# A change to a kernel

A Trainium2 kernel in raw Bass. Each change is traced through the code before it is run; then its result is given, and at the end why.

## The inputs

From the reference program:

~~~python
kernel_name = 'mk_conv_preact_d1_conv_nchw256_r2_e9e849'
_drawn_inputs = setup_inputs
def setup_inputs(seed: int=0):
    np.random.seed(seed)
    _w = jnp.asarray
    def _rec_inputs():
        import jax
        import jax.numpy as jnp
        _gk = jax.random.key(seed)
        x = -8.268e-05 + 0.9999 * jax.random.normal(jax.random.fold_in(_gk, 1), (4, 128, 112, 112), jnp.float32)
        return x
    x = _rec_inputs()
    def _L0_conv_setup():
        import jax, jax.numpy as jnp
        import numpy as np
        WS = 7
        HEADS = 8
        SHIFT = WS // 2
        key = jax.random.key(seed)
        k1, k2, k3 = jax.random.split(key, 3)
        B, C, H, W = (4, 128, 112, 112)
        x = jax.random.normal(k1, (B, C, H, W), dtype=jnp.float32)
        w_qkv = jax.random.normal(k2, (3 * C, C), dtype=jnp.float32) * (1.0 / np.sqrt(C))
        b_qkv = jax.random.normal(k3, (3 * C,), dtype=jnp.float32) * 0.02
        return {'x': x, 'w_qkv': w_qkv, 'b_qkv': b_qkv}
    _L0_conv_all = _L0_conv_setup()
    _L0_conv_in = {k: v for k, v in _L0_conv_all.items() if k in ('w_qkv', 'b_qkv')}
    del _L0_conv_all
    return {'x': x, 'L0_conv_w_qkv': _L0_conv_in['w_qkv'], 'L0_conv_b_qkv': _L0_conv_in['b_qkv']}
def setup_inputs(seed=0):
    import zlib
    import numpy as np
    out = dict(_drawn_inputs(seed))
    spreads = {}
    factors = {}
    for name, (base, spread) in spreads.items():
        noise = np.random.default_rng([zlib.crc32(name.encode()), seed]).standard_normal(out[name].shape)
        drawn = base * np.exp(spread * noise) if base else spread * noise
        out[name] = jnp.asarray(drawn.astype(out[name].dtype))
    for name, factor in factors.items():
        out[name] = (out[name] * factor).astype(out[name].dtype)
    return out
~~~

## The kernel

This version passes the check below. Parts that the changes do not touch are left out, as marked.

~~~python
import numpy as np
import concourse.bass as bass
from concourse import mybir
from contextlib import ExitStack
B, C, H, W = 4, 128, 112, 112
WS, SHIFT, HEADS, GN_GROUPS = 7, 3, 8, 32
HD = C // HEADS
PER = C // GN_GROUPS
EPS = 1e-5
TOK = WS * WS
BANDS = H // WS
NW = W // WS
GW = NW // 2
GT = GW * TOK
HP = HEADS // 2
PC = 2 * HD
QP = TOK + 1
ROWS2 = 2 * QP
PITCH = 64
PAIRS = GW // 2
BAND = WS * W
SLOTS = 2 * BANDS
GROUPS = B * BANDS * 2
STAT = 448
CHUNKS = H * W // STAT
Q_LEN = GW * ROWS2
Q_PAD = 128 - ROWS2
PIECES = 7
NEWTON = 3
X_SCALE, W_SCALE = 2.0, 64.0
R_SCALE = 64.0
def window_attention(nc, x, w_qkv, b_qkv, out):
    f32, f16, bf16, i32 = mybir.dt.float32, mybir.dt.float16, mybir.dt.bfloat16, mybir.dt.int32
    ALU, ACT, AX = mybir.AluOpType, mybir.ActivationFunctionType, mybir.AxisListType
# ... lines 35 to 37 left out
    with ctx:
        def sb(name, shape, dt=f32):
            return ctx.enter_context(nc.sbuf_tensor(name, shape, dt))
        def sem(name):
            return ctx.enter_context(nc.semaphore(name))
# ... lines 43 to 48 left out
        q_masks = sb("q_masks", [C, 2, 2 * Q_LEN + Q_PAD], f16)
        neg_max = sb("neg_max", [ROWS2, 2, HP, GW])
        neg_halves = sb("neg_halves", [ROWS2, HP, 32], bf16)
        neg_rows = sb("neg_rows", [C, ROWS2], bf16)
# ... lines 53 to 85 left out
        exp_scale = sb("exp_scale", [C, 1])
# ... lines 87 to 90 left out
        g_sum, g_var, rs, rs_t = (sb(n, [C, 8]) for n in ("g_sum", "g_var", "rs", "rs_t"))
        half_bits = sb("half_bits", [C, 8], i32)
        agg = sb("agg", [C, 2])
        mean_c, rstd_c = sb("mean_c", [C, 32]), sb("rstd_c", [C, 32])
        shift_c = sb("shift_c", [C, 1])
        psum = ctx.enter_context(nc.psum_tensor("psum", [128, 8, 512], f32))
        ROW_BANKS, COL_BANKS, OUT_BANKS = slice(0, 2), slice(2, 4), slice(6, 8)
        NEG_BANK, SUM_BANK, QK_BANK, V_BANK, INV_BANK = 0, 3, 4, 5, 5
        PLACE = [w // 2 + PAIRS * (w % 2) for w in range(GW)]
        SPARE_SUM = slice(PAIRS * ROWS2, PAIRS * ROWS2 + TOK)
        SPARE = slice(PAIRS * ROWS2, (PAIRS + 1) * ROWS2)
        loaded0 = [sem(f"loaded_first_{n}") for n in range(PIECES)]
        loaded = [None] + [sem(f"loaded_image_{b}") for b in range(1, B)]
        w_loaded, stored = sem("w_loaded"), sem("stored")
        consts, sized, fitted = sem("consts"), sem("sized"), sem("fitted")
        line_loaded, line_ready = sem("line_loaded"), sem("line_ready")
# ... lines 107 to 109 left out
        stats_done, norm_ready = sem("stats_done"), sem("norm_ready")
        waited, waited_sp, waited_pe = sem("waited"), sem("waited_sp"), sem("waited_pe")
        xn_ready, x_high, x_split = sem("xn_ready"), sem("x_high"), sem("x_split")
        k_mm, q_mm, v_mm = sem("k_mm"), sem("q_mm"), sem("v_mm")
        k_evac, k_high, k_split = sem("k_evac"), sem("k_high"), sem("k_split")
        q_high, q_low, q_masked = sem("q_high"), sem("q_low"), sem("q_masked")
        row_mm = [sem("row_mm_0"), sem("row_mm_1")]
        max_done = [sem("max_done_0"), sem("max_done_1")]
        neg_high, neg_split, neg_mm, neg_ready = (sem(n) for n in ("neg_high", "neg_split", "neg_mm", "neg_ready"))
        col_mm = [sem("col_mm_0"), sem("col_mm_1")]
        exp_done = [sem("exp_done_0"), sem("exp_done_1")]
        v_evac, sum_mm, out_mm = sem("v_evac"), sem("sum_mm"), sem("out_mm")
        inv_done, inv_high, inv_split, inv_mm = (sem(n) for n in ("inv_done", "inv_high", "inv_split", "inv_mm"))
        even_done, join_done, mixed_done, add_done = (sem(n) for n in ("even_done", "join_done", "mixed_done", "add_done"))
        def wait(engine, semaphore, count):
            if not isinstance(count, int) or count > 0:
                engine.wait_ge(semaphore, count)
        def in_windows(flat, first, n):
            rows = flat.rearrange("p (r c) -> p r c", c=W)[:, :, first:first + n * WS]
            return rows.rearrange("p r (w c) -> p w r c", c=WS)
        def pieces(half):
            if half == 0:
                return [(0, GW, 0, WS, SHIFT)]
            first = SHIFT + GW * WS
            return [(0, GW - 1, 0, WS, first), (GW - 1, 1, 0, WS - SHIFT, W - (WS - SHIFT)), (GW - 1, 1, WS - SHIFT, SHIFT, 0)]
        def token_view(tokens, piece):
            w0, n, c0, nc_, _ = piece
            return tokens[:, w0:w0 + n, :].rearrange("p w (r c) -> p w r c", c=WS)[:, :, :, c0:c0 + nc_]
        def pixel_view(flat, piece):
            w0, n, c0, nc_, first = piece
            if n > 1:
                return in_windows(flat, first, n)
            rows = flat.rearrange("p (r c) -> p r c", c=W)[:, :, first:first + nc_]
            return rows.rearrange("p r (w c) -> p w r c", c=nc_)
        block = ctx.enter_context(nc.Block())
        @block.sync
        def _(sp):
            sp.dma_start(w_nat[:, :, :], w_qkv.rearrange("(j o) c -> o j c", j=3)).then_inc(w_loaded, 16)
            sp.dma_start(bias[:, :], b_qkv.rearrange("(j o) -> o j", j=3), allow_slow_non_contiguous=True).then_inc(w_loaded, 16)
            def load_rows(b, row, n, semaphore, slot_row):
                sp.dma_start(image[:, slot_row * W:(slot_row + n) * W],
                             x_v[b, :, row * W:(row + n) * W]).then_inc(semaphore, 16)
# ... lines 152 to 160 left out
            def store_band(b, y):
                t = b * BANDS + y
                sp.wait_ge(add_done, 2 * t + 2)
                sp.sem_inc(waited_sp, 1)
                at = (y & 1) * BAND
                top = (WS - SHIFT) * W
                src = stage[:, bass.ds(at, BAND)]
                sp.dma_start(out_v[bass.ds(b, 1), :, bass.ds((y * WS + SHIFT) * W, top)].rearrange("b c n -> c (b n)"),
                             src[:, 0:top]).then_inc(stored, 16)
                sp.dma_start(out_v[bass.ds(b, 1), :, bass.ds(((y + 1) & (BANDS - 1)) * BAND, BAND - top)]
                             .rearrange("b c n -> c (b n)"), src[:, top:BAND]).then_inc(stored, 16)
            def load_band(b_static, y):
                at = (b_static % 2) * BANDS * BAND + y * BAND
                top = (WS - SHIFT) * W
                slot = image[:, bass.ds(at, BAND)]
                sp.dma_start(slot[:, 0:top], x_v[b_static, :, bass.ds((y * WS + SHIFT) * W, top)]).then_inc(loaded[b_static], 16)
                sp.dma_start(slot[:, top:BAND], x_v[b_static, :, bass.ds(((y + 1) & (BANDS - 1)) * BAND, BAND - top)]
                             ).then_inc(loaded[b_static], 16)
            def wait_stored(b, y):
                sp.wait_ge(stored, 32 * (b * BANDS + y) + 32)
                sp.sem_inc(waited_sp, 1)
# ... lines 182 to 187 left out
            with sp.Fori(2, B) as b:
                with sp.Fori(0, BANDS) as y:
                    store_band(b, y)
                    wait_stored(b, y)
        def live(g):
            return not isinstance(g, int) or 0 <= g < GROUPS
        @block.gpsimd
        def _(pool):
            nc.gpsimd.memset(ident[:, :], 0.0).then_inc(pool_chain, 1)
            pool.wait_ge(pool_chain, 1)
            nc.gpsimd.affine_select(out=ident[:, :], in_=ident[:, :], compare_op=ALU.not_equal, fill=1.0, base=0,
                                    pattern=[[-1, C]], channel_multiplier=1).then_inc(ident_made, 1)
            pool.wait_ge(sized, 1)
            nc.gpsimd.partition_all_reduce(size_all[:, :], size[:, :], C, bass.bass_isa.ReduceOp.max).then_inc(sized, 1)
            nc.gpsimd.memset(same_head[:, :, :], 0.0).then_inc(consts, 1)
            pool.wait_ge(consts, 1)
            for c in range(HP):
                for e in range(2):
                    at = c * PC + e * HD
                    nc.gpsimd.memset(same_head[c * PC:(c + 1) * PC, e, at:at + HD], 1.0).then_inc(consts, 1)
                pool.wait_ge(consts, 2 * c + 3)
            nc.gpsimd.memset(k_hi[:, :, :, TOK:PITCH], 0.0).then_inc(consts, 1)
            nc.gpsimd.memset(k_lo[:, :, :, TOK:PITCH], 0.0).then_inc(consts, 1)
            nc.gpsimd.memset(q_halves[:, :, :, TOK:QP], 0.0).then_inc(consts, 1)
            nc.gpsimd.memset(q_masks[:, :, 2 * Q_LEN:], 0.0).then_inc(consts, 1)
            nc.gpsimd.memset(neg_halves[:, :, :], 0.0).then_inc(consts, 1)
            nc.gpsimd.memset(sum_rows[:, :, :, :, :, :], 0.0).then_inc(consts, 1)
            nc.gpsimd.memset(bias_rows[:, :], 0.0).then_inc(consts, 1)
            nc.gpsimd.memset(ones_rows[:, :, :], 0.0).then_inc(consts, 1)
            pool.wait_ge(consts, 17)
            for a in range(PAIRS):
                for e in range(2):
                    nc.gpsimd.memset(sum_rows[0:TOK, a, e, :, 2 * a, e], 1.0 / R_SCALE).then_inc(consts, 1)
            nc.gpsimd.memset(ones_rows[0:1, :, 0:TOK], 1.0).then_inc(consts, 1)
            pool.wait_ge(consts, 26)
            nc.gpsimd.memset(ones_rows[PC:PC + 1, :, 0:TOK], 1.0).then_inc(consts, 1)
            pool.wait_ge(consts, 27)
            for a in range(PAIRS):
                for e in range(2):
                    nc.gpsimd.memset(sum_rows[PITCH:PITCH + TOK, a, e, :, 2 * a + 1, e], 1.0 / R_SCALE).then_inc(consts, 1)
            pool.wait_ge(consts, 35)
            pool.wait_ge(w_scaled, 6)
            nc.gpsimd.tensor_tensor(w_lo[:, :, :], w_t[:, :, :], w_hi[:, :, :], ALU.subtract).then_inc(w_split, 1)
            def split_x(g, par):
                pool.wait_ge(xn_ready, g + 1)
                wait(pool, v_mm, g - 1)
                pool.sem_inc(waited, 1)
                nc.gpsimd.tensor_scalar(xn_hi[:, par, :, 0:TOK], xn[:, :, :], 1.0, 0.0, ALU.mult, ALU.add).then_inc(x_high, 1)
                pool.wait_ge(x_high, g + 1)
                nc.gpsimd.tensor_tensor(xn_lo[:, par, :, 0:TOK], xn[:, :, :], xn_hi[:, par, :, 0:TOK],
                                        ALU.subtract).then_inc(x_split, 1)
            def split_k(g, par):
                pool.wait_ge(k_evac, g + 1)
                wait(pool, col_mm[1], g - 1)
                pool.sem_inc(waited, 1)
                k = k32[:, :].rearrange("p (w k) -> p w k", k=TOK)
                nc.gpsimd.tensor_scalar(k_hi[:, par, :, 0:TOK], k, 1.0, 0.0, ALU.mult, ALU.add).then_inc(k_high, 1)
                pool.wait_ge(k_high, g + 1)
                nc.gpsimd.tensor_tensor(k_lo[:, par, :, 0:TOK], k, k_hi[:, par, :, 0:TOK], ALU.subtract).then_inc(k_split, 1)
            def split_max(g, par):
                pool.wait_ge(max_done[0], g + 1)
                pool.wait_ge(max_done[1], g + 1)
                wait(pool, neg_mm, g)
                pool.sem_inc(waited, 1)
                nc.gpsimd.tensor_scalar(neg_halves[:, :, 0:GW], neg_max[:, par, :, :], 1.0, 0.0, ALU.mult,
                                        ALU.add).then_inc(neg_high, 1)
                pool.wait_ge(neg_high, g + 1)
                nc.gpsimd.tensor_tensor(neg_halves[:, :, GW:2 * GW], neg_max[:, par, :, :], neg_halves[:, :, 0:GW],
                                        ALU.subtract).then_inc(neg_split, 1)
            def add_image(g, t, half):
                pool.wait_ge(mixed_done, g + 2)
                if half == 0:
                    wait(pool, stored, 32 * (t - 1))
                pool.sem_inc(waited, 1)
                at, st = (t & (SLOTS - 1)) * BAND, (t & 1) * BAND
                for piece in pieces(half):
                    last = nc.gpsimd.tensor_tensor(pixel_view(stage[:, bass.ds(st, BAND)], piece),
                                                   token_view(mixed[:, half, :, :], piece),
                                                   pixel_view(image[:, bass.ds(at, BAND)], piece), ALU.add)
                last.then_inc(add_done, 1)
            def step(g, n, par):
                if live(g - 1):
                    split_max(g - 1, 1 - par)
                if live(g - 3):
                    add_image(g - 3, n - 2 + par, 1 - par)
                if live(g + 2):
                    split_x(g + 2, par)
                if live(g + 1):
                    split_k(g + 1, 1 - par)
            for g in range(-2, 4):
                step(g, g // 2, g & 1)
            with pool.Fori(2, GROUPS // 2 - 1) as n:
                step(2 * n, n, 0)
                step(2 * n + 1, n, 1)
            for g in range(GROUPS - 2, GROUPS + 3):
                step(g, g // 2, g & 1)
        @block.scalar
        def _(act):
            act.wait_ge(ident_made, 1)
            nc.scalar.copy(ident16[:, :], ident[:, 0:ROWS2]).then_inc(copies_made, 1)
            act.wait_ge(picks_found, 1)
            nc.scalar.copy(pick_window[:, :, 0:TOK], window_of[:, :, None].broadcast_to([C, GW, TOK])).then_inc(picks_made, 1)
            act.wait_ge(fitted, 1)
            act.wait_ge(w_transposed, 1)
            for w in (w_hi, w_t):
                for n in range(3):
                    nc.scalar.activation(w[:, n, :], psum[:, QK_BANK, n * C:(n + 1) * C], ACT.Identity,
                                         scale=fit[:, n:n + 1]).then_inc(w_scaled, 1)
            act.wait_ge(picks_found, 2)
            for w in range(GW):
                nc.scalar.activation(pick_head[:, w, :], own_head[:, :], ACT.Identity,
                                     scale=slot_of[:, w:w + 1]).then_inc(picks_made, 1)
            def normalise(g, t, half):
                wait(act, x_split, g)
                at = (t & (SLOTS - 1)) * BAND
                for piece in pieces(half):
                    last = nc.scalar.activation(token_view(xn, piece), pixel_view(image[:, bass.ds(at, BAND)], piece),
                                                ACT.Identity, bias=shift_c[:, 0:1], scale=rstd_c[:, 0:1])
                last.then_inc(xn_ready, 1)
            def evac_k(g):
                act.wait_ge(k_mm, g + 1)
                wait(act, k_split, g)
                nc.scalar.activation(k32[:, :], psum[:, QK_BANK, 0:GT], ACT.Identity, bias=k_bias[:, 0:1]).then_inc(k_evac, 1)
            def evac_q(g):
                act.wait_ge(q_mm, g + 1)
                wait(act, q_masked, g)
                nc.scalar.activation(q_halves[:, 0, :, 0:TOK], psum[:, QK_BANK, 0:GT].rearrange("p (w q) -> p w q", q=TOK),
                                     ACT.Identity, bias=q_bias[:, 0:1]).then_inc(q_high, 1)
            def evac_neg(g):
                act.wait_ge(neg_mm, g + 1)
                wait(act, col_mm[1], g)
                nc.scalar.copy(neg_rows[:, :], psum[:, NEG_BANK, SPARE]).then_inc(neg_ready, 1)
            def exp(g, u):
                act.wait_ge(col_mm[u], g + 1)
                wait(act, out_mm, g)
                nc.scalar.activation(probs_t[:, 2 * u:2 * u + 2, :, :].rearrange("p h a q -> p h (a q)"),
                                     psum[:, COL_BANKS, 0:PAIRS * ROWS2], ACT.Exp, scale=exp_scale[:, 0:1]).then_inc(exp_done[u], 1)
            def evac_v(g, par):
                act.wait_ge(v_mm, g + 1)
                wait(act, out_mm, g - 1)
                nc.scalar.copy(v_rows[:, par, :, :].rearrange("p a d -> p (a d)"), psum[:, V_BANK, :]).then_inc(v_evac, 1)
            def high_inverse(g):
                act.wait_ge(inv_done, g + 1)
                wait(act, inv_split, g)
                nc.scalar.copy(inv_hi[:, :], inv32[:, :]).then_inc(inv_high, 1)
            def evac_even(g):
                act.wait_ge(out_mm, g + 1)
                wait(act, join_done, g + 1)
                even = psum[:, OUT_BANKS, :].rearrange("p s (a q) -> p s a q", a=PAIRS)[:, :, :, 0:TOK]
                nc.scalar.activation(even_out[:, :, :, :], even, ACT.Identity, scale=v_scale[:, 0:1]).then_inc(even_done, 1)
            def step(g, n, par):
                if live(g):
                    evac_q(g)
                if live(g + 2):
                    normalise(g + 2, n + 1, par)
                if live(g - 2):
                    evac_even(g - 2)
                    high_inverse(g - 2)
                if live(g - 1):
                    evac_neg(g - 1)
                if live(g):
                    evac_v(g, par)
                if live(g - 1):
                    exp(g - 1, 0)
                if live(g + 1):
                    evac_k(g + 1)
                if live(g - 1):
                    exp(g - 1, 1)
            act.wait_ge(norm_ready, 1)
            step(-2, -1, 0)
            act.wait_ge(scales_ready, 1)
            for g in range(-1, 4):
                step(g, g // 2, g & 1)
            with act.Fori(2, BANDS - 1) as n:
                step(2 * n, n, 0)
                step(2 * n + 1, n, 1)
            for b in range(1, B):
                act.wait_ge(norm_ready, b + 1)
                with act.Fori(b * BANDS - 1, (b + 1) * BANDS - 1) as n:
                    step(2 * n, n, 0)
# ... lines 368 to 371 left out
        def _(dve):
            chained = [0]
            def chain(instruction):
                chained[0] += 1
                instruction.then_inc(dve_chain, 1)
                dve.wait_ge(dve_chain, chained[0])
# ... lines 378 to 406 left out
            def fit_weights():
                dve.wait_ge(sized, 2)
                chain(nc.vector.tensor_scalar(size_all[:, :], size_all[:, :], 1e-12, 1.0 / W_SCALE, ALU.max, ALU.mult))
                nc.vector.reciprocal(fit[:, :], size_all[:, :]).then_inc(fitted, 1)
            def work_out_scales():
                dve.wait_ge(fitted, 1)
                nc.vector.tensor_scalar(q_bias[:, :], bias[:, 0:1], fit[:, 0:1], X_SCALE, ALU.mult, ALU.mult)
                nc.vector.tensor_scalar(k_bias[:, :], bias[:, 1:2], fit[:, 1:2], X_SCALE, ALU.mult, ALU.mult)
                nc.vector.tensor_scalar(v_scale[:, :], even_odd[:, :], size_all[:, 2:3], 1.0 / (X_SCALE * R_SCALE), ALU.mult, ALU.mult)
                chain(nc.vector.tensor_scalar(low_rows[:, :], low_rows[:, :], -1.0, None, ALU.mult))
                chain(nc.vector.tensor_scalar(exp_scale[:, :], size_all[:, 0:1], size_all[:, 1:2], None, ALU.mult))
                nc.vector.tensor_scalar(exp_scale[:, :], exp_scale[:, :], float(HD) ** -0.5 / X_SCALE ** 2, None,
                                        ALU.mult).then_inc(scales_ready, 1)
                dve.wait_ge(line_loaded, 32)
                dve.wait_ge(consts, 35)
                for row in (slice(0, 1), slice(PC, PC + 1)):
                    chain(nc.vector.tensor_scalar(bias_line[row, :], bias_line[row, :], fit[row, 2:3], X_SCALE, ALU.mult, ALU.mult))
                    last = nc.vector.tensor_copy(bias_rows[row, :], bias_line[row, :])
                chain(last)
                row = slice(PC, PC + 1)
                nc.vector.tensor_tensor(bias_rows[row, :], bias_line[row, :], bias_rows[row, :], ALU.subtract).then_inc(line_ready, 1)
            def take_stats(at, chunk):
                nc.vector.bn_stats(stats[:, bass.ds(chunk, 1), :].rearrange("p o s -> p (o s)"),
                                   image[:, bass.ds(at, STAT)]).then_inc(stats_done, 1)
            linked = [0]
            def link(instruction):
                linked[0] += 1
                instruction.then_inc(agg_chain, 1)
                dve.wait_ge(agg_chain, linked[0])
            def grouped(rows):
                return rows[:, :].rearrange("p (g c) -> p g c", c=PER)
            def gather_channels(b):
                dve.wait_ge(stats_done, CHUNKS * (b + 1))
                link(nc.vector.bn_aggr(agg[:, :], stats[:, :, :].rearrange("p n s -> p (n s)")))
                nc.vector.tensor_copy(mean_blk[:, 0:1], agg[:, 0:1])
                link(nc.vector.tensor_copy(var_blk[:, 0:1], agg[:, 1:2]))
                nc.vector.transpose(mean_row[:, :], mean_blk[:, :])
                link(nc.vector.transpose(var_row[:, :], var_blk[:, :]))
                link(nc.vector.tensor_reduce(g_sum[:, :], grouped(mean_row), AX.X, ALU.add))
            def group_variance():
                link(nc.vector.scalar_tensor_tensor(grouped(work_a), g_sum[:, :, None].broadcast_to([C, 8, PER]), -1.0 / PER,
                                                    grouped(mean_row), ALU.mult, ALU.add))
                link(nc.vector.tensor_tensor(work_b[:, :], work_a[:, :], work_a[:, :], ALU.mult))
                link(nc.vector.tensor_tensor(work_a[:, :], work_b[:, :], var_row[:, :], ALU.add))
                link(nc.vector.tensor_reduce(g_var[:, :], grouped(work_a), AX.X, ALU.add))
                link(nc.vector.tensor_scalar(g_var[:, :], g_var[:, :], 1.0 / PER, EPS, ALU.mult, ALU.add))
            def guess_root():
                link(nc.vector.tensor_scalar(half_bits[:, :], g_var[:, :].bitcast(i32), 1, None, ALU.logical_shift_right))
                link(nc.vector.tensor_scalar(rs[:, :].bitcast(i32), half_bits[:, :], -1.0, float(0x5F3759DF), ALU.mult, ALU.add))
            def refine_root(steps):
                for _ in range(steps):
                    link(nc.vector.tensor_tensor(rs_t[:, :], rs[:, :], rs[:, :], ALU.mult))
                    link(nc.vector.scalar_tensor_tensor(rs_t[:, :], rs_t[:, :], -0.5, g_var[:, :], ALU.mult, ALU.mult))
                    link(nc.vector.scalar_tensor_tensor(rs[:, :], rs_t[:, :], 1.5, rs[:, :], ALU.add, ALU.mult))
            def scatter_groups():
                refine_root(1)
                nc.vector.tensor_scalar(grouped(mean_row), g_sum[:, :, None].broadcast_to([C, 8, PER]), 1.0 / PER, None, ALU.mult)
                link(nc.vector.tensor_scalar(grouped(var_row), rs[:, :, None].broadcast_to([C, 8, PER]), X_SCALE, None, ALU.mult))
                nc.vector.transpose(mean_c[:, :], mean_row[:, :])
                link(nc.vector.transpose(rstd_c[:, :], var_row[:, :]))
            def offer(b):
                wait(dve, xn_ready, b * 2 * BANDS)
                scatter_groups()
                nc.vector.scalar_tensor_tensor(shift_c[:, :], mean_c[:, 0:1], -1.0, rstd_c[:, 0:1], ALU.mult,
                                               ALU.mult).then_inc(norm_ready, 1)
            def low_q(g):
                dve.wait_ge(q_high, g + 1)
                nc.vector.scalar_tensor_tensor(q_halves[:, 1, :, 0:TOK], psum[:, QK_BANK, 0:GT].rearrange("p (w q) -> p w q", q=TOK),
                                               q_bias[:, 0:1], q_halves[:, 0, :, 0:TOK], ALU.add, ALU.subtract).then_inc(q_low, 1)
            def mask_q(g, par):
                dve.wait_ge(q_low, g + 1)
                wait(dve, col_mm[1], g - 1)
                both = q_masks[:, par, 0:2 * Q_LEN].rearrange("p (n e q) -> p n e q", e=2, q=QP)
                for e in range(2):
                    last = nc.vector.tensor_scalar(both[:, :, e, :], q_halves[:, :, :, :].rearrange("p l w q -> p (l w) q"),
                                                   even_odd[:, e:e + 1], None, ALU.mult)
                last.then_inc(q_masked, 1)
            def maximum(g, par, j):
                dve.wait_ge(row_mm[j], g + 1)
                wait(dve, neg_split, g - 1)
                nc.vector.tensor_reduce(neg_max[:, par, 2 * j:2 * j + 2, :], psum[0:ROWS2, ROW_BANKS, 0:GT]
                                        .rearrange("p h (w k) -> p h w k", k=TOK), AX.X, ALU.max, negate=True).then_inc(max_done[j], 1)
            def invert(g):
                dve.wait_ge(sum_mm, g + 1)
                nc.vector.reciprocal(inv32[:, :], psum[:, SUM_BANK, SPARE_SUM]).then_inc(inv_done, 1)
            def low_inverse(g):
                dve.wait_ge(inv_high, g + 1)
                wait(dve, inv_mm, g)
                nc.vector.scalar_tensor_tensor(inv_rows[:, :], inv_hi[:, :], low_rows[:, 0:1], inv32[:, :],
                                               ALU.mult, ALU.add).then_inc(inv_split, 1)
            def join(g):
                dve.wait_ge(even_done, g + 1)
                wait(dve, mixed_done, g + 1)
                odd = psum[:, OUT_BANKS, :].rearrange("p s (a q) -> p (s a) q", a=PAIRS)[:, :, QP:QP + TOK]
                last = nc.vector.scalar_tensor_tensor(summed[:, :, :], odd, v_scale[:, 1:2], even_out[:, :, :, :].rearrange("p s a q -> p (s a) q"),
                                                      ALU.mult, ALU.add)
                last.then_inc(join_done, 1)
            def scale_rows(g, par):
                dve.wait_ge(inv_mm, g + 1)
                dve.wait_ge(join_done, g + 2)
                wait(dve, add_done, g - 1)
                nc.vector.tensor_tensor(mixed[:, par, :, :].rearrange("p (a s) q -> p s a q", s=2),
                                        psum[:, INV_BANK, 0:GT].rearrange("p (s a q) -> p s a q", s=2, q=TOK),
                                        summed[:, :, :].rearrange("p (s a) q -> p s a q", s=2), ALU.mult).then_inc(mixed_done, 1)
            def step(g, n, par, chunks=(), image_at=None, first=None, before=None, after=None):
                if first:
                    first()
                if live(g):
                    low_q(g)
                if live(g - 2):
                    invert(g - 2)
                if live(g):
                    mask_q(g, par)
                if live(g - 2):
                    low_inverse(g - 2)
                    join(g - 2)
                if before:
                    before()
                if live(g):
                    maximum(g, par, 0)
                for chunk in chunks:
                    take_stats(image_at + chunk * STAT, chunk)
                if after:
                    after()
                if live(g - 2):
                    scale_rows(g - 2, par)
                if live(g):
                    maximum(g, par, 1)
            def two_steps(n, chunk=None, image_at=None):
                step(2 * n, n, 0, () if chunk is None else (chunk,), image_at)
                step(2 * n + 1, n, 1, () if chunk is None else (chunk + 1,), image_at)
            def change_image(b):
                n = b * BANDS - 3
                step(2 * n, n, 0, after=lambda: gather_channels(b))
                step(2 * n + 1, n, 1, after=group_variance)
                step(2 * n + 2, n + 1, 0, first=guess_root, after=lambda: refine_root(1))
                step(2 * n + 3, n + 1, 1, first=lambda: refine_root(NEWTON - 2), after=lambda: offer(b))
            for n in range(PIECES):
                if n == PIECES - 2:
                    fit_weights()
                dve.wait_ge(loaded0[n], 16 if n < PIECES - 1 else 32)
                for chunk in range(n * CHUNKS // PIECES, (n + 1) * CHUNKS // PIECES):
                    take_stats(chunk * STAT, chunk)
            gather_channels(0)
            group_variance()
            guess_root()
            refine_root(NEWTON - 1)
            offer(0)
            work_out_scales()
            step(0, 0, 0)
            step(1, 0, 1)
            dve.wait_ge(loaded[1], 32)
            step(2, 1, 0, (0, 1, 2), BANDS * BAND)
            step(3, 1, 1, (3, 4, 5), BANDS * BAND)
            with dve.Fori(2, BANDS - 3) as n:
                two_steps(n, 2 * n + 2, BANDS * BAND)
            for b in (1, 2):
# ... lines 564 to 566 left out
                for n in range(4):
                    dve.wait_ge(loaded[b + 1], 32 * -(-(2 * n + 2) * STAT // BAND))
                    two_steps(first + n, 2 * n, at)
                dve.wait_ge(loaded[b + 1], 32 * BANDS)
# ... lines 571 to 578 left out
        def _(pe):
# ... lines 580 to 585 left out
            pe.wait_ge(w_split, 1)
            pe.wait_ge(consts, 35)
            pe.wait_ge(copies_made, 1)
            pe.wait_ge(picks_made, GW + 1)
            products = ((w_hi, xn_hi), (w_hi, xn_lo), (w_lo, xn_hi))
            def project_k(g, par):
                pe.wait_ge(x_split, g + 1)
                wait(pe, q_low, g)
                for n, (w, xs) in enumerate(products):
                    last = nc.tensor.matmul(psum[:, QK_BANK, 0:GT], w[:, 1, :], xs[:, par, :, 0:TOK], start=n == 0, stop=n == 2)
                last.then_inc(k_mm, 1)
            def project_q(g, par):
                pe.wait_ge(k_evac, g + 1)
                for n, (w, xs) in enumerate(products):
                    last = nc.tensor.matmul(psum[:, QK_BANK, 0:GT], w[:, 0, :], xs[:, par, :, 0:TOK], start=n == 0, stop=n == 2)
                last.then_inc(q_mm, 1)
            def project_v(g, par):
                if isinstance(g, int) and g == 0:
                    pe.wait_ge(line_ready, 1)
                wait(pe, v_evac, g)
                wait(pe, mixed_done, g - 1)
                nc.tensor.matmul(psum[:, V_BANK, :].rearrange("p (a d) -> p a d", a=PAIRS), ones_rows[:, :, :].rearrange("p s k -> p (s k)"),
                                 bias_rows[:, None, :].broadcast_to([C, PAIRS, C]), start=True, stop=False, skip_group_check=True)
                for a in range(PAIRS):
                    for n, (wv, xs) in enumerate(products):
                        last = nc.tensor.matmul(psum[:, V_BANK, a * C:(a + 1) * C],
                                                xs[:, par, 2 * a:2 * a + 2, :].rearrange("p w k -> p (w k)"),
                                                wv[:, 2, :], start=False, stop=n == 2, skip_group_check=True)
                last.then_inc(v_mm, 1)
            def row_scores(g, par, j):
                if j == 0:
                    pe.wait_ge(q_masked, g + 1)
                    pe.wait_ge(k_split, g + 1)
                wait(pe, max_done[1 - j], g + j)
                for w in range(GW):
                    for n, (low, k) in enumerate(((0, k_hi), (0, k_lo), (Q_LEN, k_hi))):
                        for h in (2 * j, 2 * j + 1):
                            rows = slice(h * PC, (h + 1) * PC)
                            last = nc.tensor.matmul(psum[0:ROWS2, ROW_BANKS.start + h - 2 * j, w * TOK:(w + 1) * TOK],
                                                    q_masks[rows, par, low + w * ROWS2:low + (w + 1) * ROWS2], k[rows, par, w, 0:TOK],
                                                    start=n == 0, stop=n == 2, skip_group_check=True)
                last.then_inc(row_mm[j], 1)
            def turn_max(g):
                pe.wait_ge(neg_split, g + 1)
                nc.tensor.matmul(psum[:, NEG_BANK, SPARE], neg_halves[:, :, :].rearrange("p h r -> p (h r)"), ident16[0:ROWS2, :],
                                 start=True, stop=True, skip_group_check=True).then_inc(neg_mm, 1)
            def scores_of_keys(g, par, u, first):
                for a in range(PAIRS):
                    for n, (k, low) in enumerate(((k_hi, 0), (k_lo, 0), (k_hi, Q_LEN))):
                        for s in range(2):
                            w, side = 2 * a + s, slice(PITCH * s, PITCH * (s + 1))
                            for h in (2 * u, 2 * u + 1):
                                rows = slice(h * PC, (h + 1) * PC)
                                last = nc.tensor.matmul(psum[side, COL_BANKS.start + h % 2, a * ROWS2:(a + 1) * ROWS2], k[rows, par, w, :],
                                                        q_masks[rows, par, low + w * ROWS2:low + (w + 1) * ROWS2],
                                                        start=first and a == 0 and n == 0, stop=not first and n == 2, skip_group_check=True)
                return last
            def less_maximum(u, first):
                for a in range(PAIRS):
                    for h in (2 * u, 2 * u + 1):
                        rows = slice(h * PC, (h + 1) * PC)
                        last = nc.tensor.matmul(psum[:, COL_BANKS.start + h % 2, a * ROWS2:(a + 1) * ROWS2],
                                                pick_window[rows, 2 * a:2 * a + 2, :].rearrange("p w k -> p (w k)"),
                                                neg_rows[rows, :], start=first and a == 0, stop=not first, skip_group_check=True)
                return last
            def column_scores(g, par, u):
                if u == 0:
                    wait(pe, exp_done[1], g)
                    wait(pe, inv_done, g)
                    scores_of_keys(g, par, u, True)
                    pe.wait_ge(neg_ready, g + 1)
                    last = less_maximum(u, False)
                else:
                    pe.wait_ge(exp_done[0], g + 1)
                    less_maximum(u, True)
                    last = scores_of_keys(g, par, u, False)
                last.then_inc(col_mm[u], 1)
            def sum_keys(g):
                pe.wait_ge(exp_done[0], g + 1)
                pe.wait_ge(exp_done[1], g + 1)
                for a in range(PAIRS):
                    for e in range(2):
                        for c in range(HP):
                            last = nc.tensor.matmul(psum[c * PC:(c + 1) * PC, SUM_BANK, SPARE_SUM],
                                                    sum_rows[:, a, e, :, :, :].rearrange("p t w s -> p (t w s)"),
                                                    probs_t[:, c, a, e * QP:e * QP + TOK],
                                                    start=a + e == 0, stop=a + e == PAIRS, skip_group_check=True)
                last.then_inc(sum_mm, 1)
            def weigh(g, par):
                pe.wait_ge(v_evac, g + 1)
                wait(pe, join_done, g + 1)
                pe.sem_inc(waited_pe, 1)
                for a in range(PAIRS):
                    for c in range(HP):
                        for s in range(2):
                            side = slice(PITCH * s, PITCH * (s + 1))
                            last = nc.tensor.matmul(psum[c * PC:(c + 1) * PC, OUT_BANKS.start + s, a * C:a * C + ROWS2],
                                                    v_rows[side, par, a, c * PC:(c + 1) * PC], probs_t[side, c, a, :],
                                                    start=True, stop=True, skip_group_check=True)
                last.then_inc(out_mm, 1)
            def spread_inverse(g, after_v=True):
                pe.wait_ge(inv_split, g + 1)
                if after_v:
                    pe.wait_ge(v_evac, g + 3)
                else:
                    pe.wait_ge(mixed_done, g + 1)
                for w in range(GW):
                    last = nc.tensor.matmul(psum[:, INV_BANK, PLACE[w] * TOK:(PLACE[w] + 1) * TOK], pick_head[:, w, :], inv_rows[:, :],
                                            start=True, stop=True, skip_group_check=True)
                last.then_inc(inv_mm, 1)
            def step(g, par):
                if live(g - 2):
                    sum_keys(g - 2)
                    weigh(g - 2, par)
                if live(g):
                    project_v(g, par)
                if live(g - 1):
                    turn_max(g - 1)
                    column_scores(g - 1, 1 - par, 0)
                if live(g):
                    row_scores(g, par, 0)
                if live(g - 2):
                    spread_inverse(g - 2, live(g))
                if live(g + 1):
                    project_k(g + 1, 1 - par)
                if live(g - 1):
                    column_scores(g - 1, 1 - par, 1)
                if live(g):
                    row_scores(g, par, 1)
                if live(g + 1):
                    project_q(g + 1, 1 - par)
            for g in range(-1, 2):
                step(g, g & 1)
            with pe.Fori(1, GROUPS // 2 - 1) as n:
                step(2 * n, 0)
                step(2 * n + 1, 1)
            for g in range(GROUPS - 2, GROUPS + 2):
                step(g, g & 1)
_INS = ["x", "L0_conv_w_qkv", "L0_conv_b_qkv"]
_OUT = (B, C, H, W)
def kernel(**inputs):
# ... lines 727 to 731 left out
    for name in _INS:
        a = _np.ascontiguousarray(inputs[name])
        arrays[f"in_{name}_dram"] = a
        args.append(nc.dram_tensor(f"in_{name}_dram", a.shape, mybir.dt.from_np(a.dtype), kind="ExternalInput").ap())
    args.append(nc.dram_tensor("out_dram", _OUT, mybir.dt.float32, kind="ExternalOutput").ap())
# ... lines 737 to 740 left out
~~~

## The check

Each version is built for the chip and then run in the instruction-level simulator with its race detector on. The run must end, and the outputs must be finite and agree with the reference within bounds. A version can fail by a data race, a semaphore race, a deadlock, NaN or inf, wrong values, a read of memory that it has not written, or a refusal by the build. The simulator fills memory that was never written with NaN and refuses most reads of bytes that still belong to an earlier tile.

## Change 1, to the kernel above

~~~diff
--- before.py
+++ after.py
@@ -94,7 +94,7 @@
         mean_c, rstd_c = sb("mean_c", [C, 32]), sb("rstd_c", [C, 32])
         shift_c = sb("shift_c", [C, 1])
         psum = ctx.enter_context(nc.psum_tensor("psum", [128, 8, 512], f32))
-        ROW_BANKS, COL_BANKS, OUT_BANKS = slice(0, 2), slice(2, 4), slice(6, 8)
+        ROW_BANKS, COL_BANKS, OUT_BANKS = slice(0, 2), (slice(6, 8), slice(2, 4)), slice(6, 8)
         NEG_BANK, SUM_BANK, QK_BANK, V_BANK, INV_BANK = 0, 3, 4, 5, 5
         PLACE = [w // 2 + PAIRS * (w % 2) for w in range(GW)]
         SPARE_SUM = slice(PAIRS * ROWS2, PAIRS * ROWS2 + TOK)
@@ -116,7 +116,7 @@
         row_mm = [sem("row_mm_0"), sem("row_mm_1")]
         max_done = [sem("max_done_0"), sem("max_done_1")]
         neg_high, neg_split, neg_mm, neg_ready = (sem(n) for n in ("neg_high", "neg_split", "neg_mm", "neg_ready"))
-        col_mm = [sem("col_mm_0"), sem("col_mm_1")]
+        col_mm = sem("col_mm")
         exp_done = [sem("exp_done_0"), sem("exp_done_1")]
         v_evac, sum_mm, out_mm = sem("v_evac"), sem("sum_mm"), sem("out_mm")
         inv_done, inv_high, inv_split, inv_mm = (sem(n) for n in ("inv_done", "inv_high", "inv_split", "inv_mm"))
@@ -238,7 +238,7 @@
                                         ALU.subtract).then_inc(x_split, 1)
             def split_k(g, par):
                 pool.wait_ge(k_evac, g + 1)
-                wait(pool, col_mm[1], g - 1)
+                wait(pool, col_mm, g - 1)
                 pool.sem_inc(waited, 1)
                 k = k32[:, :].rearrange("p (w k) -> p w k", k=TOK)
                 nc.gpsimd.tensor_scalar(k_hi[:, par, :, 0:TOK], k, 1.0, 0.0, ALU.mult, ALU.add).then_inc(k_high, 1)
@@ -268,12 +268,12 @@
             def step(g, n, par):
                 if live(g - 1):
                     split_max(g - 1, 1 - par)
+                if live(g):
+                    split_k(g, par)
                 if live(g - 3):
                     add_image(g - 3, n - 2 + par, 1 - par)
                 if live(g + 2):
                     split_x(g + 2, par)
-                if live(g + 1):
-                    split_k(g + 1, 1 - par)
             for g in range(-2, 4):
                 step(g, g // 2, g & 1)
             with pool.Fori(2, GROUPS // 2 - 1) as n:
@@ -315,13 +315,13 @@
                                      ACT.Identity, bias=q_bias[:, 0:1]).then_inc(q_high, 1)
             def evac_neg(g):
                 act.wait_ge(neg_mm, g + 1)
-                wait(act, col_mm[1], g)
+                wait(act, col_mm, g)
                 nc.scalar.copy(neg_rows[:, :], psum[:, NEG_BANK, SPARE]).then_inc(neg_ready, 1)
             def exp(g, u):
-                act.wait_ge(col_mm[u], g + 1)
+                act.wait_ge(col_mm, g + 1)
                 wait(act, out_mm, g)
                 nc.scalar.activation(probs_t[:, 2 * u:2 * u + 2, :, :].rearrange("p h a q -> p h (a q)"),
-                                     psum[:, COL_BANKS, 0:PAIRS * ROWS2], ACT.Exp, scale=exp_scale[:, 0:1]).then_inc(exp_done[u], 1)
+                                     psum[:, COL_BANKS[u], 0:PAIRS * ROWS2], ACT.Exp, scale=exp_scale[:, 0:1]).then_inc(exp_done[u], 1)
             def evac_v(g, par):
                 act.wait_ge(v_mm, g + 1)
                 wait(act, out_mm, g - 1)
@@ -337,21 +337,20 @@
                 nc.scalar.activation(even_out[:, :, :, :], even, ACT.Identity, scale=v_scale[:, 0:1]).then_inc(even_done, 1)
             def step(g, n, par):
                 if live(g):
-                    evac_q(g)
+                    evac_k(g)
+                if live(g - 1):
+                    evac_neg(g - 1)
                 if live(g + 2):
                     normalise(g + 2, n + 1, par)
                 if live(g - 2):
+                    high_inverse(g - 2)
                     evac_even(g - 2)
-                    high_inverse(g - 2)
-                if live(g - 1):
-                    evac_neg(g - 1)
                 if live(g):
                     evac_v(g, par)
+                if live(g + 1):
+                    evac_q(g + 1)
                 if live(g - 1):
                     exp(g - 1, 0)
-                if live(g + 1):
-                    evac_k(g + 1)
-                if live(g - 1):
                     exp(g - 1, 1)
             act.wait_ge(norm_ready, 1)
             step(-2, -1, 0)
@@ -475,7 +474,7 @@
                                                q_bias[:, 0:1], q_halves[:, 0, :, 0:TOK], ALU.add, ALU.subtract).then_inc(q_low, 1)
             def mask_q(g, par):
                 dve.wait_ge(q_low, g + 1)
-                wait(dve, col_mm[1], g - 1)
+                wait(dve, col_mm, g - 1)
                 both = q_masks[:, par, 0:2 * Q_LEN].rearrange("p (n e q) -> p n e q", e=2, q=QP)
                 for e in range(2):
                     last = nc.vector.tensor_scalar(both[:, :, e, :], q_halves[:, :, :, :].rearrange("p l w q -> p (l w) q"),
@@ -512,11 +511,11 @@
                 if first:
                     first()
                 if live(g):
-                    low_q(g)
+                    mask_q(g, par)
                 if live(g - 2):
                     invert(g - 2)
-                if live(g):
-                    mask_q(g, par)
+                for chunk in chunks:
+                    take_stats(image_at + chunk * STAT, chunk)
                 if live(g - 2):
                     low_inverse(g - 2)
                     join(g - 2)
@@ -524,12 +523,12 @@
                     before()
                 if live(g):
                     maximum(g, par, 0)
-                for chunk in chunks:
-                    take_stats(image_at + chunk * STAT, chunk)
+                if live(g - 2):
+                    scale_rows(g - 2, par)
+                if live(g + 1):
+                    low_q(g + 1)
                 if after:
                     after()
-                if live(g - 2):
-                    scale_rows(g - 2, par)
                 if live(g):
                     maximum(g, par, 1)
             def two_steps(n, chunk=None, image_at=None):
@@ -553,6 +552,7 @@
             refine_root(NEWTON - 1)
             offer(0)
             work_out_scales()
+            step(-1, -1, 1)
             step(0, 0, 0)
             step(1, 0, 1)
             dve.wait_ge(loaded[1], 32)
@@ -589,13 +589,13 @@
             pe.wait_ge(picks_made, GW + 1)
             products = ((w_hi, xn_hi), (w_hi, xn_lo), (w_lo, xn_hi))
             def project_k(g, par):
-                pe.wait_ge(x_split, g + 1)
-                wait(pe, q_low, g)
+                pe.wait_ge(q_low, g + 1)
                 for n, (w, xs) in enumerate(products):
                     last = nc.tensor.matmul(psum[:, QK_BANK, 0:GT], w[:, 1, :], xs[:, par, :, 0:TOK], start=n == 0, stop=n == 2)
                 last.then_inc(k_mm, 1)
             def project_q(g, par):
-                pe.wait_ge(k_evac, g + 1)
+                pe.wait_ge(x_split, g + 1)
+                wait(pe, k_evac, g)
                 for n, (w, xs) in enumerate(products):
                     last = nc.tensor.matmul(psum[:, QK_BANK, 0:GT], w[:, 0, :], xs[:, par, :, 0:TOK], start=n == 0, stop=n == 2)
                 last.then_inc(q_mm, 1)
@@ -616,50 +616,41 @@
                 if j == 0:
                     pe.wait_ge(q_masked, g + 1)
                     pe.wait_ge(k_split, g + 1)
+                    wait(pe, neg_ready, g)
                 wait(pe, max_done[1 - j], g + j)
                 for w in range(GW):
                     for n, (low, k) in enumerate(((0, k_hi), (0, k_lo), (Q_LEN, k_hi))):
                         for h in (2 * j, 2 * j + 1):
                             rows = slice(h * PC, (h + 1) * PC)
-                            last = nc.tensor.matmul(psum[0:ROWS2, ROW_BANKS.start + h - 2 * j, w * TOK:(w + 1) * TOK],
-                                                    q_masks[rows, par, low + w * ROWS2:low + (w + 1) * ROWS2], k[rows, par, w, 0:TOK],
+                            last = nc.tensor.matmul(psum[:, ROW_BANKS.start + h - 2 * j, w * TOK:(w + 1) * TOK],
+                                                    q_masks[rows, par, low + w * ROWS2:low + w * ROWS2 + 128], k[rows, par, w, 0:TOK],
                                                     start=n == 0, stop=n == 2, skip_group_check=True)
                 last.then_inc(row_mm[j], 1)
             def turn_max(g):
                 pe.wait_ge(neg_split, g + 1)
                 nc.tensor.matmul(psum[:, NEG_BANK, SPARE], neg_halves[:, :, :].rearrange("p h r -> p (h r)"), ident16[0:ROWS2, :],
                                  start=True, stop=True, skip_group_check=True).then_inc(neg_mm, 1)
-            def scores_of_keys(g, par, u, first):
+            def column_scores(g, par):
+                wait(pe, exp_done[1], g)
+                wait(pe, inv_done, g)
+                wait(pe, join_done, g + 1)
                 for a in range(PAIRS):
                     for n, (k, low) in enumerate(((k_hi, 0), (k_lo, 0), (k_hi, Q_LEN))):
                         for s in range(2):
                             w, side = 2 * a + s, slice(PITCH * s, PITCH * (s + 1))
-                            for h in (2 * u, 2 * u + 1):
+                            for h in range(HP):
                                 rows = slice(h * PC, (h + 1) * PC)
-                                last = nc.tensor.matmul(psum[side, COL_BANKS.start + h % 2, a * ROWS2:(a + 1) * ROWS2], k[rows, par, w, :],
-                                                        q_masks[rows, par, low + w * ROWS2:low + (w + 1) * ROWS2],
-                                                        start=first and a == 0 and n == 0, stop=not first and n == 2, skip_group_check=True)
-                return last
-            def less_maximum(u, first):
+                                nc.tensor.matmul(psum[side, COL_BANKS[h // 2].start + h % 2, a * ROWS2:(a + 1) * ROWS2], k[rows, par, w, :],
+                                                 q_masks[rows, par, low + w * ROWS2:low + (w + 1) * ROWS2],
+                                                 start=a == 0 and n == 0, stop=False, skip_group_check=True)
+                pe.wait_ge(neg_ready, g + 1)
                 for a in range(PAIRS):
-                    for h in (2 * u, 2 * u + 1):
+                    for h in range(HP):
                         rows = slice(h * PC, (h + 1) * PC)
-                        last = nc.tensor.matmul(psum[:, COL_BANKS.start + h % 2, a * ROWS2:(a + 1) * ROWS2],
+                        last = nc.tensor.matmul(psum[:, COL_BANKS[h // 2].start + h % 2, a * ROWS2:(a + 1) * ROWS2],
                                                 pick_window[rows, 2 * a:2 * a + 2, :].rearrange("p w k -> p (w k)"),
-                                                neg_rows[rows, :], start=first and a == 0, stop=not first, skip_group_check=True)
-                return last
-            def column_scores(g, par, u):
-                if u == 0:
-                    wait(pe, exp_done[1], g)
-                    wait(pe, inv_done, g)
-                    scores_of_keys(g, par, u, True)
-                    pe.wait_ge(neg_ready, g + 1)
-                    last = less_maximum(u, False)
-                else:
-                    pe.wait_ge(exp_done[0], g + 1)
-                    less_maximum(u, True)
-                    last = scores_of_keys(g, par, u, False)
-                last.then_inc(col_mm[u], 1)
+                                                neg_rows[rows, :], start=False, stop=True, skip_group_check=True)
+                last.then_inc(col_mm, 1)
             def sum_keys(g):
                 pe.wait_ge(exp_done[0], g + 1)
                 pe.wait_ge(exp_done[1], g + 1)
@@ -694,26 +685,25 @@
                                             start=True, stop=True, skip_group_check=True)
                 last.then_inc(inv_mm, 1)
             def step(g, par):
+                if live(g):
+                    project_v(g, par)
+                if live(g - 1):
+                    turn_max(g - 1)
                 if live(g - 2):
                     sum_keys(g - 2)
                     weigh(g - 2, par)
-                if live(g):
-                    project_v(g, par)
-                if live(g - 1):
-                    turn_max(g - 1)
-                    column_scores(g - 1, 1 - par, 0)
                 if live(g):
                     row_scores(g, par, 0)
                 if live(g - 2):
                     spread_inverse(g - 2, live(g))
                 if live(g + 1):
-                    project_k(g + 1, 1 - par)
+                    project_q(g + 1, 1 - par)
                 if live(g - 1):
-                    column_scores(g - 1, 1 - par, 1)
+                    column_scores(g - 1, 1 - par)
                 if live(g):
                     row_scores(g, par, 1)
                 if live(g + 1):
-                    project_q(g + 1, 1 - par)
+                    project_k(g + 1, 1 - par)
             for g in range(-1, 2):
                 step(g, g & 1)
             with pe.Fori(1, GROUPS // 2 - 1) as n:
~~~

### Trace

1. The hunks, in order.
- `COL_BANKS` becomes a pair: u=0 uses banks 6–7 (also `OUT_BANKS`), u=1 uses banks 2–3.
- `col_mm` becomes one semaphore.
- Pool: `split_k` waits on `col_mm`; the step calls `split_k(g, par)` after `split_max`.
- ACT: `evac_neg` and `exp` use the new semaphore and banks. The step order is evac_k(g), evac_neg, normalise, high_inverse, evac_even, evac_v, evac_q(g+1), exp 0, exp 1.
- DVE: mask_q first, statistics earlier, then scale_rows, `low_q(g+1)` and `after`; a new `step(-1, -1, 1)`.
- PE: q is projected before k. `row_scores` writes 128 partitions from 128 `q_masks` columns. `column_scores` handles all four head pairs and waits on `join_done`. The step is reordered.

2. Is the wider operand in bounds and written? Q_LEN = 8·100 = 800 and Q_PAD = 28, so `q_masks` has 1628 columns. The last slice, low=800, w=7, is 1500..1628, exactly the end. For low=0, w=7 it is 700..828, which enters the low half; `mask_q` wrote that before `q_masked`. Columns 1600..1628 are zeroed for both parities by `memset(q_masks[:, :, 2 * Q_LEN:], 0.0)`, and PE does `pe.wait_ge(consts, 35)`. The extra output rows 100..127 are finite, and `maximum` reads only `0:ROWS2`.

3. Does the full-height write to bank 0 collide with `evac_neg`, which reads bank 0 columns 400..500? `row_scores(g)` now has `wait(pe, neg_ready, g)`, so evac_neg(g-1) is over. Its columns 0..392 do not touch SPARE. `turn_max(g-1)` overwrites nothing in use: `neg_split` ≥ g implies both maxima of g-1, through `split_max`. `maximum(g, ·, 0)` follows `row_mm[0]`, hence follows evac_neg(g-1), so ACT and DVE never read bank 0 together.

4. Banks 6–7 now hold both the outputs and the u=0 scores. What do the `join_done` counts mean? `weigh(g)` waits for g+1 before join(g) can exist, while `scale_rows(g)` waits for g+2 after join(g). So the semaphore starts one ahead, by an increment in lines left out; `mixed_done` shows the same offset. Then `wait(pe, join_done, g + 1)` in `column_scores(g)` means join(g-1) is done. At PE step 10, weigh(8) writes banks 6–7, evac_even(8) reads them, join(8) reads them after `even_done`, and column_scores(9) needs join_done ≥ 10, which is join(8). At step 11, sum_keys(9) waits both `exp_done` for 10 before weigh(9) writes. Both directions are closed. At g=0 the wait is for 1, the same value weigh(0) needs.

5. Bank 3 also holds SUM at columns 400..449. column_scores(9) waits inv_done ≥ 9, so invert(8) has read it; sum_keys(9) comes after exp(9,1). No ACT/DVE overlap remains there.

6. Accumulation bits. In `column_scores` each head pair has its own bank: 6, 7, 2, 3. The a=0, n=0 matmul for s=0 clears quadrants 0–1 of the whole bank, and s=1 clears quadrants 2–3. Later a=1..3 find clear bits and overwrite, n=1,2 add, and the negative maximum adds with start=False. The Trainium skill says a first_mm clears the bank across the written quadrants, not the data, so this yields the full sum. Each bank sees one row tile h in both loops, so different row tiles never write one bank together. In `row_scores`, each w's start clears bits of already finished w groups, which is harmless; h=0,1 go to banks 0,1, and j=1 waits `max_done[0]`.

7. The QK bank 4 ring is q, then k. project_q(g) waits k_evac ≥ g, so evac_k(g-1) has read the bank. evac_q then low_q follow through `q_high`. project_k(g) waits q_low ≥ g+1, after both readers. Its removed `x_split` wait is covered because project_q(g) on the same queue waited it. `q_halves`: evac_q(g+1) waits q_masked ≥ g+1, which is mask_q(g). `k32`: evac_k(g) waits k_split ≥ g.

8. Parity buffers. mask_q(g) and split_k(g) wait col_mm ≥ g-1, which is column_scores(g-2); row_scores(g-2) precedes it on PE, whose matmuls complete in order. evac_neg(g) waits col_mm ≥ g, freeing `neg_rows`. split_x(g) waits v_mm ≥ g-1; q and k of g-2 precede that project_v. `probs_t`: exp waits out_mm ≥ g, after sum_keys(g-1) and weigh(g-1).

9. Deadlock, first trips. PE step -1: project_q(0) needs x_split 1, from Pool step -2 and ACT step -2. ACT step -1 runs normalise(1) and evac_q(0). DVE step(-1) runs low_q(0) after `work_out_scales`, and PE project_k(0) proceeds. ACT step 0 runs evac_k(0), Pool step 0 split_k(0), DVE step 0 mask_q(0), then row_scores(0) runs.

10. Middle trip g=10. PE: v(10), turn_max(9), sum_keys(8), weigh(8). row_scores(10,0) needs evac_k(10) from k_mm of step 9, split_k(10), mask_q(10) and neg_ready 10, all before any later PE work. spread_inverse(8) needs evac_v(10) and low_inverse(8), which needs high_inverse(8). ACT reaches both after normalise(12), which needs only split_x(11) from Pool step 9. project_q(11) needs evac_k(10). column_scores(9) needs join(8), which DVE does before `maximum(10, 0)`. row_scores(10,1) needs that maximum. DVE scale_rows(8) needs the spread already issued; low_q(11) needs evac_q(11), which ACT runs before the exps. project_k(11) follows. No cycle.

11. Image change, b=1. `offer(1)` runs in DVE step 29 and waits xn_ready ≥ 32, from normalise(31) in ACT step 29, before ACT's wait for norm_ready 2 ahead of step 30. The low_q(30) before offer needs evac_q(30), also in ACT step 29. It closes. Statistics move earlier within a step, still after that step's `loaded` waits in the printed callers.

12. Tail. At g=127 `live(g + 1)` is false, so no q or k of group 128. Steps to 129 drain weigh(127) and spread_inverse(127) with `mixed_done` 128, that is scale_rows(126). The ACT and DVE tails are partly left out: kernel. Their group ranges need not change, because no call is shifted beyond g+1 or below g-2.

13. Weighing. No fault was reached. The riskiest access is the scores written into banks 6–7, closed by `wait(pe, join_done, g + 1)` one way and the `exp_done` waits in `sum_keys` the other. Next is the full-height row write, closed by `wait(pe, neg_ready, g)`. The forecast is a pass, with residual doubt over lines not printed.

Verdict before the run: it passes the check (chance of passing: 88 in 100).

### Result

The version passed the check.

## Why change 1 passed

A near version failed with a data race:

~~~text
PsumBankConflict: PSUM bank conflict (core 0): PE WRITE(psum) and the earlier Activation READ(psum) both use PSUM bank 0, partitions 0-31, and nothing orders them: the earlier instruction is Activation instruction #27 and engine PE is only synchronized with Activation instructions through #26.
Prior Instruction I-661 : ACT TensorCopy wait:S[neg_mm]>=1 out=[dt.bfloat16@neg_rows_set:[[100, 128], [1, 100]]] in=[dt.float32@psum_set+400:[[4096, 128], [1, 100]]]  update:S[neg_ready]++1
[cut]
~~~

From that version to this one:

~~~diff
--- before.py
+++ after.py
@@ -617,4 +617,5 @@
                     pe.wait_ge(q_masked, g + 1)
                     pe.wait_ge(k_split, g + 1)
+                    wait(pe, neg_ready, g)
                 wait(pe, max_done[1 - j], g + j)
                 for w in range(GW):
~~~

The reorder could most easily have broken at PSUM bank 0, which holds both the row scores (`ROW_BANKS`) and the turned maxima (`NEG_BANK`, `SPARE`).

In the kernel before the change, PE ran `column_scores(g - 1, 1 - par, 0)` ahead of `row_scores(g, par, 0)`. Its `pe.wait_ge(neg_ready, g + 1)` therefore held PE until `evac_neg(g-1)` had read bank 0. The change moves `column_scores` behind `row_scores`, and that cover goes. The added `wait(pe, neg_ready, g)` under `j == 0` restores it: neg_ready ≥ g means evac_neg(g-1) is finished.

The near version lacks exactly that line. Its message names I-661, which waits `neg_mm>=1` and reads bank 0 at offset 400, so it is `evac_neg(0)`. The PE write is likely the first matmul of `row_scores(1, 0)`. Of the remaining waits, `k_split` reaches furthest on ACT, to `evac_k(1)`; `q_masked` reaches only the earlier `evac_q(1)`. `evac_k(1)` stands directly before `evac_neg(0)` on ACT, so it is likely instruction #26, one short of #27.

The columns differ (0 to 391 against 400 to 499). The Trainium skill's PSUM page decides the case: two engines collide by bank and quadrant, whatever the address. The message applies the same rule to bank 0, partitions 0-31.

On a chip. No chip run of this version is shown, and a pass in the simulator leaves that open.

The trace in hindsight. The forecast was right. Step 3 reached the deciding place: it asked whether the full-height write to bank 0 meets `evac_neg`, and closed it with `wait(pe, neg_ready, g)`, the line whose absence fails the near version. Step 13 ranked banks 6–7 first and this line second.



Step 4 inferred from the printed counts an increment of `join_done` in left-out lines, and step 12 relied on partly left-out ACT and DVE tails. The simulator pass settles both doubts for this checker: the run ended without a race or deadlock.

To carry over. When a reorder on PE moves a block that waits on another engine's PSUM read, list the later writes to that same bank which its wait had covered, and check by bank and quadrant, not by column, that each still follows the read.
